# A change to a kernel

A Trainium2 kernel in raw Bass. Each change is traced through the code before it is run; then its result is given, and at the end why.

## The inputs

The reference program's inputs, by name, type and shape:

~~~text
x: float32 [64, 32, 256]
ctx_1024: float32 [64, 257, 256]
L0_xattn_Wq: float32 [256, 256]
L0_xattn_bq: float32 [256]
L0_xattn_Aq: float32 [8, 256]
L0_xattn_Bq: float32 [256, 8]
L0_xattn_Wk: float32 [256, 256]
L0_xattn_bk: float32 [256]
L0_xattn_Ak: float32 [8, 256]
L0_xattn_Bk: float32 [256, 8]
L0_xattn_Wv: float32 [256, 256]
L0_xattn_bv: float32 [256]
L0_xattn_Av: float32 [8, 256]
L0_xattn_Bv: float32 [256, 8]
L0_xattn_Wo: float32 [256, 256]
L0_xattn_bo: float32 [256]
L0_xattn_Ao: float32 [8, 256]
L0_xattn_Bo: float32 [256, 8]
L0_attn_ln1_g: float32 [256]
L0_attn_ln1_b: float32 [256]
L0_attn_ln2_g: float32 [256]
L0_attn_ln2_b: float32 [256]
L0_attn_tm_mu_k: float32 [256]
L0_attn_tm_mu_v: float32 [256]
L0_attn_tm_mu_r: float32 [256]
L0_attn_time_decay: float32 [256]
L0_attn_time_first: float32 [256]
L0_attn_Wk: float32 [256, 256]
L0_attn_Wv: float32 [256, 256]
L0_attn_Wr: float32 [256, 256]
L0_attn_Wo: float32 [256, 256]
L0_attn_router_w: float32 [256, 8]
L0_attn_cm_mu_k: float32 [8, 256]
L0_attn_cm_mu_r: float32 [8, 256]
L0_attn_eWk: float32 [8, 256, 512]
L0_attn_eWv: float32 [8, 512, 256]
L0_attn_eWr: float32 [8, 256, 256]
L0_ffn_w1s: float32 [256, 1024]
L0_ffn_w2s: float32 [256, 1024]
L0_ffn_w3s: float32 [1024, 256]
L0_ffn_W1: float32 [8, 256, 1024]
L0_ffn_W2: float32 [8, 256, 1024]
L0_ffn_W3: float32 [8, 1024, 256]
L0_ffn_Wg: float32 [256, 8]
~~~

## The kernel

This version passes the check below. Parts that the changes do not touch are left out, as marked.

~~~python
from contextlib import ExitStack
import concourse.bass as bass
from concourse import mybir
P = 128
F32 = mybir.dt.float32
BF16 = mybir.dt.bfloat16
I32 = mybir.dt.int32
U32 = mybir.dt.uint32
ALU = mybir.AluOpType
ACT = mybir.ActivationFunctionType
AX = mybir.AxisListType.X
EPS = 1e-5
# ... lines 13 to 15 left out
class Step:
    def __init__(self, trip, offset, ring):
        self.trip, self.offset, self.ring = trip, offset, ring
        self.n = trip * ring + offset
        self.slot = offset % ring
        self.lap = trip + offset // ring
    def back(self, k, count):
        s = Step(self.trip, self.offset - k, self.ring)
        return s if not isinstance(s.n, int) or 0 <= s.n < count else None
# ... lines 25 to 33 left out
def need(eng, sem, value):
    if not isinstance(value, int) or value > 0:
        eng.wait_ge(sem, value)
class Order:
    def __init__(self, eng, sem, per, step=0):
        self.eng, self.sem, self.per, self.step, self.k = eng, sem, per, step, 0
    def then(self, ins):
        ins.then_inc(self.sem, 1)
        self.k += 1
    def settle(self):
        self.eng.drain()
# ... lines 45 to 49 left out
def perceiver_block(nc, x_in, ctx_in, Wq, bq, Aq, Bq, Wk, bk, Ak, Bk, Wv, bv, Av, Bv, Wo, bo, Ao, Bo,
                    ln1_g, ln1_b, ln2_g, ln2_b, mu_k, mu_v, mu_r, decay, first, tWk, tWv, tWr, tWo,
                    router_w, cm_mu_k, cm_mu_r, eWk, eWv, eWr, w1s, w2s, w3s, W1, W2, W3, Wg, out):
    BATCH, S, D = x_in.shape
    T = ctx_in.shape[1]
    KD = D // P
    G = BATCH * S // P
# ... lines 57 to 72 left out
    with cx, nc.allow_non_contiguous_dma(reason="per-channel vectors, one element a partition"):
        def sb(name, shape, dt=F32, where=cx):
            return where.enter_context(nc.sbuf_tensor(name, shape, dt))
        def sem(name):
            return cx.enter_context(nc.semaphore(name))
# ... lines 78 to 85 left out
        a_x2 = sb("a_x2", [P, G, D])
# ... lines 87 to 95 left out
        ws12 = a_x2[:].rearrange("p c d -> p (c d)").rearrange("p (i k h) -> p i k h", i=2, k=KD)
# ... lines 97 to 102 left out
        picked = sem("picked")
        def wait_picked(pool, before, s):
            if isinstance(s.n, int):
                pool.wait_ge(picked, before + s.n + 1)
            else:
                pool.drain()
# ... lines 109 to 117 left out
        g2 = sb("g2", [P, D])
        b2 = sb("b2", [P, D])
# ... lines 120 to 125 left out
        ld_y, ld_yc, wneg_done, zero_out = (sem(n) for n in ("ld_y", "ld_yc", "wneg_done", "zero_out"))
        xs = ExitStack()
        with xs:
# ... lines 129 to 170 left out
            ld_x, ld_w, ld_l, ld_lora = (sem(n) for n in ("ld_x", "ld_w", "ld_l", "ld_lora"))
            ld_ctx = [sem(f"ld_ctx{i}") for i in range(N3)]
            const_ord = sem("const_ord")
            pe_set, dv_set, pe_wt, ac_wt = (sem(n) for n in ("pe_set", "dv_set", "pe_wt", "ac_wt"))
            pe_t0, pe_t1, pe_q, pe_v, pe_s, pe_pt, pe_o, pe_w = (sem(n) for n in (
                "pe_t0", "pe_t1", "pe_q", "pe_v", "pe_s", "pe_pt", "pe_o", "pe_w"))
            dv_t0, dv_v, dv_o, dv_w, dv_ln0, dv_ln1, dv_max = (sem(n) for n in (
                "dv_t0", "dv_v", "dv_o", "dv_w", "dv_ln0", "dv_ln1", "dv_max"))
            ac_t1, ac_q, ac_exp, ac_pt, ac_o = (sem(n) for n in ("ac_t1", "ac_q", "ac_exp", "ac_pt", "ac_o"))
            po_r0, po_r1, po_xb, po_last = (sem(n) for n in ("po_r0", "po_r1", "po_xb", "po_last"))
            CONSTS = 8
            STEPS = G + 3
            with nc.Block() as block:
                @block.sync
                def _(sp):
# ... lines 186 to 204 left out
                    sp.dma_start(g2[:], row(ln2_g)).then_inc(ld_y, 16)
                    sp.dma_start(b2[:], row(ln2_b)).then_inc(ld_y, 16)
# ... lines 207 to 216 left out
                def _(pool):
# ... lines 218 to 237 left out
                    def time_mix_constants(part):
                        if part == 0:
                            pool.wait_ge(ld_y, 16 * 7)
                            pool.wait_ge(ld_yc, 16 * 7)
                            nc.gpsimd.tensor_scalar(one_mu[:], mu[:], -1.0, 1.0, ALU.mult, ALU.add)
# ... lines 243 to 245 left out
                            for j in range(BG):
                                pool.drain()
# ... lines 248 to 250 left out
                            for k in range(KD):
                                nc.gpsimd.tensor_scalar(w_pad[:, k], w_pad[:, k], wneg[:, k:k + 1], None, ALU.add)
                            pool.drain()
                            nc.gpsimd.memset(w_pad[:, :, :, 0:1], NEG)
                        else:
                            i = part - 1
                            for k in range(KD):
                                for h, m in enumerate((mu, one_mu)):
                                    nc.gpsimd.tensor_scalar(mixed_w[:, i, k, h], mixed_w[:, i, k, 1], m[:, i, k:k + 1],
                                                            None, ALU.mult)
# ... lines 261 to 266 left out
                    def body(s):
                        a, d = s.back(0, G), s.back(3, G)
                        if a and s.back(-1, G):
                            rstd0(s.back(-1, G))
# ... lines 271 to 279 left out
                        if a:
                            pool.wait_ge(dv_ln0, s.n * 4 + 4)
                            nc.gpsimd.tensor_tensor(xz[:, s.n], xz[:, s.n], bo_b[:], ALU.add).then_inc(po_xb, 1)
# ... lines 283 to 287 left out
                def _(pe):
# ... lines 289 to 319 left out
                    def context_T(s, j):
                        if j == 0:
                            pe.wait_ge(ld_ctx[s.slot], s.lap * 16 + 16)
# ... lines 323 to 393 left out
                    def body(s):
                        a, b, c = s.back(0, G), s.back(1, G), s.back(2, G)
# ... lines 396 to 411 left out
                        if a and s.back(-1, G):
                            hidden_T(s.back(-1, G))
# ... lines 414 to 418 left out
                def _(act):
# ... lines 420 to 431 left out
                    def body(s):
                        a, b, c = s.back(0, G), s.back(1, G), s.back(2, G)
# ... lines 434 to 456 left out
                        if isinstance(s.n, int) and s.n == 0:
                            act.wait_ge(ld_yc, 16 * 7)
                            nc.scalar.activation(wneg[:], wd[:], ACT.Exp)
                            act.drain()
# ... lines 461 to 463 left out
                def _(dve):
                    dve.wait_ge(pe_set, 8)
                    for i in range(2):
                        nc.vector.tensor_scalar(lora_bT[:, 2 * i:2 * i + 2].rearrange("r i k p -> r (i k p)"),
                                                banks[i][0:R, :], LORA_SCALE, None, ALU.mult).then_inc(dv_set, 1)
                    dve.wait_ge(pe_set, 10)
                    nc.vector.tensor_copy(last_T[:].rearrange("p k b -> p (k b)"), banks[2][:, 0:KD * BATCH]).then_inc(dv_set, 1)
                    for i in range(4):
                        dve.wait_ge(pe_set, 10 + KD * (i + 1))
                        w = w_T[:, i].rearrange("p k o -> p (k o)")
                        nc.vector.tensor_tensor(w, banks[3 + i][:], w, ALU.add).then_inc(dv_set, 1)
                    def norm_stats(o, src, st, mv, var):
# ... lines 476 to 478 left out
                        o.then(nc.vector.tensor_scalar(var, mv[:, 1:2], EPS, None, ALU.add))
                    def norm_apply(o, dst, src, mv, rstd):
                        o.then(nc.vector.tensor_scalar(dst, src, mv[:, 0:1], rstd, ALU.subtract, ALU.mult))
# ... lines 482 to 496 left out
                    def body(s):
                        a, b, c, d = (s.back(k, G) for k in range(4))
                        n0 = ln0(s.back(-1, G)) if a and s.back(-1, G) else None
# ... lines 500 to 510 left out
                        if d:
                            dve.wait_ge(po_r1, d.n * 2 + 1)
                            norm_apply(n1, a_x2[:, d.n], x1[:, d.n], mv1[:, 0, d.slot], rs1[:, 0, d.slot])
                            norm_stats(n1, a_x2[:, d.n], st1[:, 1, d.slot], mv1[:, 1, d.slot], var1[:, 1, d.slot])
                        if a:
                            dve.wait_ge(pe_v, a.n + 1)
                            need(dve, pe_o, a.n - N3 + 1)
                            nc.vector.tensor_tensor(v_own[:, a.slot], bV[:, 0:D], bv_b[:], ALU.add).then_inc(dv_v, 1)
                            copy_T0(a, 2, kT[:, a.slot, 3], 512)
                        if c:
                            dve.wait_ge(pe_w, c.n * 2 + 2)
                            dve.wait_ge(po_xb, c.n + 1)
                            nc.vector.tensor_tensor(x1[:, c.n], bW[:, 0:D], xz[:, c.n], ALU.add).then_inc(dv_w, 1)
                        if d:
                            dve.wait_ge(po_r1, d.n * 2 + 2)
                            norm_apply(n1, xz[:, d.n], a_x2[:, d.n], mv1[:, 1, d.slot], rs1[:, 1, d.slot])
                            n1.close()
                        if b:
# ... lines 529 to 533 left out
                            o.then(nc.vector.tensor_scalar(o_nat[:, b.slot], bO[:, 0:D], srec[:, b.slot], None, ALU.mult))
                        if n0:
                            copy_hidden(s.back(-1, G))
                        if a:
# ... lines 538 to 540 left out
                            o.then(nc.vector.tensor_scalar(snm[:, a.slot], smx[:, a.slot], -float(D) ** -0.5, None, ALU.mult))
# ... lines 542 to 553 left out
        cm_mu = sb("cm_mu", [P, 2, E, KD], where=moe)
        logits = sb("logits", [P, G, E], where=moe)
        ld_moe = [sem(f"ld_moe{i}") for i in range(4)]
        ei_out = [sem(f"ei_out{i}") for i in range(2)]
        ys = ExitStack()
        with ys:
            def yb(name, shape, dt=F32):
                return sb(name, shape, dt, ys)
            NY = 2
            def pad(name):
                return yb(name, [P, NY, KD, BG, SP1])
            def flat(name):
                return yb(name, [P, NY, KD * P])
            z_in = yb("z_in", [P, NY, D])
            xn, kp, vp, pp, e1b, e2b, evb, aa, bb = (pad(n) for n in (
                "xn", "kp", "vp", "pp", "e1b", "e2b", "evb", "aa", "bb"))
            d1, d2, qq, d3, d4, e1, e2, e2v, e1a, e1bb, er, r_lim, rw = (flat(n) for n in (
                "d1", "d2", "qq", "d3", "d4", "e1", "e2", "e2v", "e1a", "e1bb", "er", "r_lim", "rw"))
            z3 = yb("z3", [P, NY, D])
            ei = yb("ei", [P, NY, D])
            ei_shift = yb("ei_shift", [P, NY, D])
            eiT = yb("eiT", [P, NY, KD, P])
            st3 = yb("st3", [P, NY, 6])
            mv3 = yb("mv3", [P, NY, 2])
            var3 = yb("var3", [P, NY, 1])
            rs3 = yb("rs3", [P, NY, 1])
            bZ, bKV, bR, bX, bE, bL = banks[0:6]
            y_pad = sem("y_pad")
# ... lines 582 to 593 stand in the diff
            def body_of(t, s):
                return t[:, s.slot, :, :, 1:SP1].rearrange("p k j s -> p (k j) s")
            def before(t, s):
                return t[:, s.slot, :, :, 0:S].rearrange("p k j s -> p (k j) s")
            def line(t, s):
                return t[:, s.slot].rearrange("p k j s -> p (k j s)")
            def seqs(t, s):
                return t[:, s.slot].rearrange("p (q s) -> p q s", s=S)
            with nc.Block() as block:
                @block.sync
                def _(sp):
                    sp.dma_start(ewk_sb[:], eWk.rearrange("e (k p) f -> p e k f", p=P)).then_inc(ld_moe[0], 16)
                    sp.dma_start(ewr_sb[:], eWr.rearrange("e (k p) f -> p e k f", p=P)).then_inc(ld_moe[1], 16)
                    sp.dma_start(ewv_sb[:], eWv.rearrange("e (k p) f -> p e k f", p=P)).then_inc(ld_moe[2], 16)
                    sp.dma_start(rows_e[0:1, 0:D], zero_row[:]).then_inc(zero_out, 16)
                    for i, m in enumerate((cm_mu_k, cm_mu_r)):
                        for e in range(E):
                            sp.dma_start(cm_mu[:, i, e], m[e].rearrange("(k p) -> p k", p=P)).then_inc(ld_moe[3], 16)
# ... lines 612 to 618 stand in the diff
                    sweep(sp, YSTEPS, YPEEL, NY, body, YTAIL)
                    sp.wait_ge(zero_out, 16)
                    for i in range(NY):
                        sp.wait_ge(ei_out[i], 32 * G // NY)
                @block.gpsimd
                def _(pool):
                    for t in (xn, e1b, evb, e2b, vp):
                        nc.gpsimd.memset(t[:, :, :, :, 0:1], 0.0)
                    nc.gpsimd.memset(kp[:, :, :, :, 0:1], NEG).then_inc(y_pad, 1)
                    def iota(t, pattern, channel):
                        nc.gpsimd.iota(t, pattern, base=0, channel_multiplier=channel,
                                       allow_small_or_imprecise_dtypes=True).then_inc(rt_consts, 1)
                    iota(iota_e[:], [[1, E]], 0)
                    iota(iota_bf[:], [[1, P]], 0)
                    iota(tile_bf[:], [[1, NT1]], 0)
                    iota(tile_lo[:], [[P, G]], 0)
                    iota(iota_t[:], [[1, NT1]], 0)
                    iota(chunk_id[:], [[1, G]], 0)
                    iota(part_id[:], [[0, 1]], 1)
                    nc.gpsimd.memset(ones_e[:], 1.0).then_inc(rt_consts, 1)
                    nc.gpsimd.memset(before_m[:], 1.0).then_inc(rt_consts, 1)
                    nc.gpsimd.memset(ones_m[:], 1.0).then_inc(rt_consts, 1)
                    nc.gpsimd.memset(chunk_on[:], 1.0)
                    pool.drain()
                    nc.gpsimd.memset(chunk_on[:, :, 0:1], 0.0).then_inc(rt_consts, 1)
# ... lines 644 to 650 stand in the diff
                            nc.gpsimd.tensor_tensor(seqs(d2, w), body_of(kp, w), body_of(pp, w), ALU.subtract).then_inc(po_d2, 1)
                        if v:
# ... lines 653 to 670 stand in the diff
                            pool.wait_ge(ac_e2b, w.n + 1)
                            need(pool, dv_scan, w.n - NY + 1)
                            nc.gpsimd.tensor_tensor(body_of(evb, w), body_of(e2b, w), body_of(vp, w), ALU.mult).then_inc(po_ev, 1)
                            pool.wait_ge(ac_e2, w.n + 1)
                            need(pool, dv_rw, w.n - NY + 1)
# ... lines 676 to 682 stand in the diff
                def _(pe):
                    def products(s, i):
                        for m in range(KD):
                            o = (bKV, bKV, bR)[i][:, (i % 2 * KD + m) * P:(i % 2 * KD + m + 1) * P]
                            for k in range(KD):
                                for h in range(2):
                                    last = nc.tensor.matmul(o.rearrange("p (j s) -> p j s", j=BG),
                                                            mixed_w[:, i, k, h, m * P:(m + 1) * P],
                                                            xn[:, s.slot, k, :, 1 - h:1 - h + S],
                                                            start=k == 0 and h == 0, stop=k == KD - 1 and h == 1)
                        return last
                    def body(s):
                        a, b, x, g = s.back(0, G), s.back(1, G), s.back(4, G), s.back(6, G)
                        if b:
                            pe.wait_ge(ac_z, b.n + 1)
                            need(pe, ac_kv, b.n)
                            products(b, 0)
                            products(b, 1).then_inc(pe_kv, 1)
                        if a:
                            pe.wait_ge(ac_zin, a.n + 1)
                            need(pe, ac_z, a.n)
                            for k in range(KD):
# ... lines 705 to 711 stand in the diff
                            last.then_inc(pe_e, 1)
                        if b:
                            need(pe, dv_r, b.n)
                            products(b, 2).then_inc(pe_r, 1)
                        if g:
                            pe.wait_ge(ac_ei, g.n + 1)
                            need(pe, dv_lg, g.n)
                            for k in range(KD):
                                last = nc.tensor.matmul(bL[:, 0:E], eiT[:, g.slot, k], r_w[:, k], start=k == 0, stop=k == KD - 1)
                            last.then_inc(pe_l, 1)
                        if x:
                            pe.wait_ge(dv_rw, x.n + 1)
                            need(pe, dv_x2, x.n)
                            for k in range(KD):
                                last = nc.tensor.matmul(bX[:, 0:D], rw[:, x.slot, k * P:(k + 1) * P], t_wo[:, k],
                                                        start=k == 0, stop=k == KD - 1)
                            last.then_inc(pe_x, 1)
                    sweep(pe, YSTEPS, YPEEL, NY, body, YTAIL)
                @block.scalar
                def _(act):
                    act.wait_ge(y_pad, 1)
                    def copy_in(s):
                        need(act, pe_z, s.n - NY + 1)
                        nc.scalar.activation(z_in[:, s.slot], xz[:, s.n], ACT.Copy).then_inc(ac_zin, 1)
                    def body(s):
                        a, b, w, d, g = (s.back(k, G) for k in (0, 1, 2, 5, 6))
                        if b:
                            act.wait_ge(pe_kv, b.n + 1)
                            need(act, po_e2v, b.n - NY + 1)
                            need(act, dv_qq, b.n - NY + 1)
# ... lines 742 to 751 left out
                            last.then_inc(ac_z, 1)
                        if g:
                            act.wait_ge(pe_e, g.n + 1)
                            need(act, pe_l, g.n - NY + 1)
                            nc.scalar.activation(eiT[:, g.slot].rearrange("p k t -> p (k t)"), bE[:, 0:KD * P],
                                                 ACT.Copy).then_inc(ac_ei, 1)
                        if w:
                            act.wait_ge(dv_r, w.n + 1)
                            need(act, dv_rw, w.n - NY + 1)
                            nc.scalar.activation(er[:, w.slot], r_lim[:, w.slot], ACT.Exp, scale=-1.0).then_inc(ac_r, 1)
                            need(act, dv_scan, w.n - NY + 1)
                            need(act, po_ev, w.n - NY + 1)
                            act.wait_ge(dv_d1, w.n + 1)
                            for k in range(KD):
                                last = nc.scalar.activation(e1b[:, w.slot, k, :, 1:SP1],
                                                            d1[:, w.slot, k * P:(k + 1) * P].rearrange("p (j s) -> p j s", s=S),
                                                            ACT.Exp, bias=wneg[:, k:k + 1])
                            last.then_inc(ac_e1b, 1)
                            act.wait_ge(po_d2, w.n + 1)
                            nc.scalar.activation(body_of(e2b, w), seqs(d2, w), ACT.Exp).then_inc(ac_e2b, 1)
                            act.wait_ge(dv_d3, w.n + 1)
                            need(act, po_num, w.n - NY + 1)
                            nc.scalar.activation(e1[:, w.slot], d3[:, w.slot], ACT.Exp).then_inc(ac_e1, 1)
                            act.wait_ge(po_d4, w.n + 1)
                            need(act, po_e2v, w.n - NY + 1)
                            for k in range(KD):
                                last = nc.scalar.activation(e2[:, w.slot, k * P:(k + 1) * P], d4[:, w.slot, k * P:(k + 1) * P],
                                                            ACT.Exp, bias=u_c[:, k:k + 1])
                            last.then_inc(ac_e2, 1)
# ... lines 781 to 787 stand in the diff
                    sweep(act, YSTEPS, YPEEL, NY, body, YTAIL)
                @block.vector
                def _(dve):
                    dve.wait_ge(y_pad, 1)
                    def body(s):
                        b, w, v, x, d, g = (s.back(k, G) for k in range(1, 7))
                        if w:
                            dve.wait_ge(ac_kv, w.n + 1)
                            need(dve, po_d4, w.n - NY + 1)
                            nc.vector.tensor_tensor_scan(line(pp, w), w_pad[:].rearrange("p k j s -> p (k j s)"),
                                                         line(kp, w), NEG, ALU.add, ALU.max).then_inc(dv_pp, 1)
                        if v:
                            dve.wait_ge(ac_e1b, v.n + 1)
                            dve.wait_ge(ac_e2b, v.n + 1)
                            need(dve, po_num, v.n - NY + 1)
                            nc.vector.tensor_tensor_scan(line(bb, v), line(e1b, v), line(e2b, v), 0.0, ALU.mult, ALU.add)
                            dve.wait_ge(po_ev, v.n + 1)
                            nc.vector.tensor_tensor_scan(line(aa, v), line(e1b, v), line(evb, v), 0.0, ALU.mult,
# ... lines 806 to 814 stand in the diff
                            nc.vector.tensor_tensor(seqs(d1, w), before(pp, w), body_of(pp, w), ALU.subtract).then_inc(dv_d1, 1)
                            for k in range(KD):
                                last = nc.vector.scalar_tensor_tensor(
                                    qq[:, w.slot, k * P:(k + 1) * P].rearrange("p (j s) -> p j s", s=S),
                                    kp[:, w.slot, k, :, 1:SP1], u_c[:, k:k + 1], pp[:, w.slot, k, :, 0:S], ALU.add, ALU.max)
                            last.then_inc(dv_qq, 1)
                            dve.drain()
# ... lines 822 to 831 stand in the diff
                            nc.vector.reciprocal(e1bb[:, v.slot], e1bb[:, v.slot])
                        if b:
                            dve.wait_ge(pe_r, b.n + 1)
                            need(dve, ac_r, b.n - NY + 1)
                            nc.vector.tensor_scalar(r_lim[:, b.slot], bR[:, 0:KD * P], -R_LOW, None, ALU.max).then_inc(dv_r, 1)
                        if x:
                            dve.wait_ge(pe_x, x.n + 1)
                            nc.vector.tensor_tensor(a_x2[:, x.n], bX[:, 0:D], a_x2[:, x.n], ALU.add).then_inc(dv_x2, 1)
                        if v or x:
                            dve.drain()
                        if v:
                            dve.wait_ge(po_num, v.n + 1)
                            need(dve, pe_x, v.n - NY + 1)
                            nc.vector.tensor_tensor(rw[:, v.slot], e1a[:, v.slot], e1bb[:, v.slot], ALU.mult).then_inc(dv_rw, 1)
                        if x:
                            nc.vector.bn_stats(st3[:, x.slot], a_x2[:, x.n])
                        if g:
                            dve.wait_ge(pe_l, g.n + 1)
                            nc.vector.tensor_copy(logits[:, g.n], bL[:, 0:E]).then_inc(dv_lg, 1)
                        if x:
                            dve.drain()
                            nc.vector.bn_aggr(mv3[:, x.slot], st3[:, x.slot])
# ... lines 854 to 859 stand in the diff
                def rb(name, shape, dt=F32):
                    return sb(tag + name, shape, dt, rs)
                tile_id = iota_t[:, 0:tiles]
                mx, total = rb("mx", [P, G]), rb("total", [P, G])
                pr = rb("pr", [P, G, E])
                top, at = rb("top", [P, G, 8]), rb("at", [P, G, 8], U32)
                at_f = rb("at_f", [P, choices, G])
                hot = rb("hot", [P, choices, G, E])
                mask = rb("mask", [P, G, E], BF16)
                tot_ec, run_ec, pos = rb("tot_ec", [P, E, G]), rb("run_ec", [P, E, G]), rb("pos", [P, G, E])
                cmp_eg = rb("cmp_eg", [P, E, G])
                n_tiles, t_end, base = rb("n_tiles", [P, E]), rb("t_end", [P, E]), rb("base", [P, E])
                cmp_te = rb("cmp_te", [P, tiles, E])
                te_f = rb("te_f", [P, tiles])
                prod = rb("prod", [P, choices, G, E])
                slot_f, slot_i = rb("slot_f", [P, choices, G]), rb("slot_i", [P, choices, G], I32)
                q_i, r_i = rb("q_i", [P, choices, G], I32), rb("r_i", [P, choices, G], I32)
                q_f, r_f = rb("q_f", [P, choices, G], BF16), rb("r_f", [P, choices, G], BF16)
                hot_r = rb("hot_r", [P, choices, G, P], BF16)
                hot_q = rb("hot_q", [P, choices, G, tiles], BF16)
                hot_cp = rb("hot_cp", [P, choices, G, 2, tiles], BF16)
                table_p = rb("table_p", [P, tiles])
                bC, bTab = banks[0], banks[7]
                s_mask, s_cnt, s_hot, s_tab = (sem(tag + n) for n in ("mask", "cnt", "hot", "tab"))
                if softmax:
                    s_sub, s_exp = sem(tag + "sub"), sem(tag + "exp")
                with nc.Block() as block:
                    if pool_work:
# ... lines 888 to 915 left out
                    def _(dve):
                        def step(ins):
                            dve.drain()
# ... lines 919 to 927 left out
                        if softmax:
                            step(nc.vector.reduce_max(mx[:], scores_in[:], AX))
                            nc.vector.tensor_tensor(pr[:], scores_in[:], over_e(mx[:]), ALU.subtract).then_inc(s_sub, 1)
# ... lines 931 to 933 left out
                            tt(pr[:], pr[:], over_e(total[:]), ALU.mult)
# ... lines 935 to 937 left out
                        dve.drain()
                        for c in range(G):
                            nc.vector.max_index(at[:, c], top[:, c], src[:, c])
                        dve.drain()
                        if weights is not None:
                            tt(total[:], top[:, :, 0], top[:, :, 1], ALU.add)
                            step(nc.vector.reciprocal(total[:], total[:]))
                            for k in range(choices):
                                nc.vector.tensor_tensor(weights[:, k], top[:, :, k], total[:], ALU.mult)
# ... lines 947 to 950 left out
                        if choices == 2:
                            nc.vector.tensor_tensor(mask[:], hot[:, 0], hot[:, 1], ALU.add).then_inc(s_mask, 1)
# ... lines 953 to 956 left out
                        step(nc.vector.tensor_tensor_scan(run_ec[:].rearrange("p e c -> p (e c)"),
                                                          chunk_on[:].rearrange("p e c -> p (e c)"),
                                                          tot_ec[:].rearrange("p e c -> p (e c)"), 0.0, ALU.mult, ALU.add))
                        tt(cmp_eg[:], over_g(run_ec[:, :, G - 1]), tile_lo[:].unsqueeze(1).to_broadcast([P, E, G]), ALU.is_gt)
                        step(nc.vector.reduce_sum(n_tiles[:], cmp_eg[:], AX))
                        step(nc.vector.tensor_tensor_scan(t_end[:], ones_e[:], n_tiles[:], 0.0, ALU.mult, ALU.add))
                        tt(base[:], t_end[:], n_tiles[:], ALU.subtract)
                        step(nc.vector.tensor_scalar(base[:], base[:], float(P), None, ALU.mult))
                        tt(run_ec[:], run_ec[:], tot_ec[:], ALU.subtract)
                        tt(run_ec[:], run_ec[:], over_g(base[:]), ALU.add)
                        tt(pos[:], bC[:, 0:G * E].rearrange("p (c e) -> p c e", e=E),
                           run_ec[:].rearrange("p e c -> p c e"), ALU.add)
                        tt(cmp_te[:], t_end[:].unsqueeze(1).to_broadcast([P, tiles, E]),
                           tile_id.unsqueeze(2).to_broadcast([P, tiles, E]), ALU.is_le)
                        for k in range(choices):
                            nc.vector.tensor_tensor(prod[:, k], hot[:, k], pos[:], ALU.mult)
# ... lines 973 to 987 left out
                        dve.drain()
                        for k in range(choices):
                            nc.vector.tensor_tensor(hot_r[:, k], iota_bf[:].unsqueeze(1).to_broadcast([P, G, P]),
                                                    r_f[:, k].unsqueeze(2).to_broadcast([P, G, P]), ALU.is_equal)
                            nc.vector.tensor_tensor(hot_cp[:, k, :, 0], hot_q[:, k],
                                                    chunk_id[:].unsqueeze(2).to_broadcast([P, G, tiles]), ALU.mult)
                            nc.vector.tensor_scalar(hot_cp[:, k, :, 1], hot_q[:, k], part_id[:], None,
                                                    ALU.mult).then_inc(s_hot, 1)
                        dve.wait_ge(s_tab, 1)
                        step(nc.vector.tensor_copy(table_p[:], bTab[:, tiles:2 * tiles]))
                        nc.vector.scalar_tensor_tensor(table[:], bTab[:, 0:tiles], float(P), table_p[:], ALU.mult, ALU.add)
# ... lines 999 to 1002 left out
        def add_x2():
            for c in range(0, G, 4):
                nc.gpsimd.tensor_tensor(x1[:, c:c + 4], x1[:, c:c + 4], a_x2[:, c:c + 4], ALU.add)
        routing("r1_", 2, NT1, logits, True, table1, expert1, slot1, gate, add_x2)
        ws3 = mixed_w[:].rearrange("p i k h d -> p (i k h d)")[:, 0:HC * D].rearrange("p (f d) -> p f d", d=D)
        ld_s = sem("ld_s")
        rows_y = nc.dram_tensor("rows_y", [NT1 * P, D], F32).ap()
        with ExitStack() as ms:
# ... lines 1011 to 1024 left out
            (pe_a, pe_r, pe_h, pe_y, ac_p, ac_sig, ac_relu, dv_d, dv_x, dv_sq, dv_y, po_mu, ac_wk) = (
                sem("m_" + n) for n in ("pe_a pe_r pe_h pe_y ac_p ac_sig ac_relu dv_d dv_x dv_sq dv_y "
                                        "po_mu ac_wk").split())
            got = [sem(f"m_got{i}") for i in range(NM)]
            put = [sem(f"m_put{i}") for i in range(NM)]
            MSTEPS = NT1 + 2
            with nc.Block() as block:
# ... lines 1032 to 1046 left out
                def _(pe):
                    for i in range(3):
                        pe.wait_ge(ld_moe[i], 16)
                    def body(s):
                        a, b, d = (s.back(k, NT1) for k in range(3))
                        if a:
                            pe.wait_ge(got[a.slot], a.lap * 16 + 16)
# ... lines 1054 to 1080 left out
                def _(act):
                    act.wait_ge(ld_moe[0], 16)
                    def body(s):
                        a, b = s.back(0, NT1), s.back(1, NT1)
# ... lines 1085 to 1101 left out
                def _(dve):
                    def body(s):
                        a, b, d = (s.back(k, NT1) for k in range(3))
                        if a:
                            dve.wait_ge(ac_p, a.n + 1)
                            nc.vector.tensor_tensor(diffT[:, a.slot].rearrange("p k t -> p (k t)"), bA[:, KD * P:],
                                                    prevT[:, a.slot].rearrange("p k t -> p (k t)"), ALU.subtract).then_inc(dv_d, 1)
                            dve.drain()
                            dve.wait_ge(po_mu, a.n + 1)
                            need(dve, pe_r, a.n - NM + 1)
                            for i, o in enumerate((xk, xr)):
                                for k in range(KD):
                                    last = nc.vector.scalar_tensor_tensor(o[:, a.slot, k], diffT[:, a.slot, k],
                                                                          mu_e[:, a.slot, i, k:k + 1], prevT[:, a.slot, k],
                                                                          ALU.mult, ALU.add)
                            last.then_inc(dv_x, 1)
                        if b:
                            dve.wait_ge(ac_relu, b.n + 1)
                            need(dve, pe_y, b.n - NM + 1)
                            nc.vector.tensor_tensor(hT[:, b.slot].rearrange("p f t -> p (f t)"), bH[:], h_relu[:, b.slot], ALU.mult).then_inc(dv_sq, 1)
                        if d:
                            dve.wait_ge(pe_y, d.n + 1)
                            dve.wait_ge(ac_sig, d.n + 1)
                            need(dve, put[d.slot], d.lap * 16)
                            nc.vector.tensor_tensor(y[:, d.slot], bY[:, 0:D], sig[:, d.slot], ALU.mult).then_inc(dv_y, 1)
# ... lines 1127 to 1155 left out
        c_got = [sem(f"c_got{i}") for i in range(KEPT)]
        class Geglu:
            def __init__(self, tag):
                self.pe_u, self.pe_g, self.pe_y, self.ac_g, self.dv_h, self.dv_y = (
                    sem(tag + n) for n in ("pe_u", "pe_g", "pe_y", "ac_g", "dv_h", "dv_y"))
# ... lines 1161 to 1176 left out
            def products(self, dve, u, parity):
                for half in range(2):
# ... lines 1179 to 1182 left out
                    nc.vector.tensor_tensor(hT[:, parity, half * HH:(half + 1) * HH].rearrange("p f t -> p (f t)"),
                                            bG[half][:], act_g[:, half], ALU.mult).then_inc(self.dv_h, 1)
# ... lines 1185 to 1190 left out
            def add_shared(self, dve, u, parity, chunk):
                dve.wait_ge(self.pe_y, u + 1)
                nc.vector.tensor_tensor(xz[:, chunk], bY[parity][:, 0:D], xz[:, chunk], ALU.add).then_inc(self.dv_y, 1)
        with ExitStack() as cs:
# ... lines 1195 to 1201 left out
            pe_z, pe_l, ac_z, dv_x, dv_var, dv_z, dv_l, po_r = (sem("c_" + n) for n in (
                "pe_z pe_l ac_z dv_x dv_var dv_z dv_l po_r").split())
            ge = Geglu("c_")
            got = c_got
            put = [sem(f"c_put{i}") for i in range(NC)]
            CSTEPS, CPEEL, CTAIL = G + 2, 5, 5
            with nc.Block() as block:
# ... lines 1209 to 1217 left out
                def _(pool):
                    def body(s):
                        a, b = s.back(0, G), s.back(1, G)
# ... lines 1221 to 1228 left out
                        if b:
                            pool.wait_ge(dv_var, b.n + 1)
# ... lines 1231 to 1233 left out
                def _(pe):
                    pe.wait_ge(ld_s, 16 * 4)
                    def body(s):
                        a, u, v = s.back(0, G), s.back(1, SHARED_C), s.back(2, SHARED_C)
# ... lines 1238 to 1255 left out
                def _(act):
                    def body(s):
                        a, u = s.back(0, G), s.back(1, SHARED_C)
# ... lines 1259 to 1268 left out
                def _(dve):
                    def body(s):
                        a, b, u, v = s.back(0, G), s.back(1, G), s.back(1, SHARED_C), s.back(3, SHARED_C)
                        if a:
                            dve.wait_ge(got[a.slot], a.lap * 32 + 32)
                            nc.vector.scalar_tensor_tensor(xz[:, a.n], ya[:, a.slot], gate[:, 0, bass.ds(a.n, 1)],
                                                           x1[:, a.n], ALU.mult, ALU.add)
                            dve.drain()
                            nc.vector.scalar_tensor_tensor(xz[:, a.n], yb2[:, a.slot], gate[:, 1, bass.ds(a.n, 1)],
                                                           xz[:, a.n], ALU.mult, ALU.add).then_inc(dv_x, 1)
                            dve.drain()
                            nc.vector.bn_stats(st4[:, a.slot], xz[:, a.n])
                            dve.drain()
                            nc.vector.bn_aggr(mv4[:, a.slot], st4[:, a.slot])
                            dve.drain()
                            need(dve, po_r, a.n - NC + 1)
                            nc.vector.tensor_scalar(var4[:, a.slot], mv4[:, a.slot, 1:2], EPS, None, ALU.add).then_inc(dv_var, 1)
                        if v:
                            ge.add_shared(dve, v.n, v.slot % 2, v.n)
                        if a:
                            dve.wait_ge(po_r, a.n + 1)
                            need(dve, pe_z, a.n - NC + 1)
                            need(dve, put[a.slot], a.lap * 16)
                            nc.vector.tensor_scalar(z4[:, a.slot], xz[:, a.n], mv4[:, a.slot, 0:1], rs4[:, a.slot],
                                                    ALU.subtract, ALU.mult).then_inc(dv_z, 1)
                        if u:
                            ge.products(dve, u.n, u.slot % 2)
                        if b:
                            dve.wait_ge(pe_l, b.n + 1)
                            nc.vector.tensor_copy(logits2[:, b.n], bL[:, 0:E]).then_inc(dv_l, 1)
                    sweep(dve, CSTEPS, CPEEL, NC, body, CTAIL)
        ge = Geglu("f_")
# ... lines 1301 to 1307 stand in the diff
            def fb(name, shape, dt=F32):
                return sb(name, shape, dt, fs)
            we12 = fb("we12", [P, NF, 2, KD, H])
            we3 = fb("we3", [P, NF, HC, D])
            pick = fb("pick_f", [P, NZ, 1], U32)
            zr = fb("zr", [P, NZ, D])
            zT = fb("zT_f", [P, NF, KD, P])
            yr = fb("yr", [P, NF, D])
            yg = x1
            pe_z, ac_z, e_sum, e_out = (sem("f_" + n) for n in "pe_z ac_z e_sum e_out".split())
            got_w12 = [sem(f"f_got_w12{i}") for i in range(NF)]
            got_w3 = [sem(f"f_got_w3{i}") for i in range(NF)]
            got_g = [sem(f"f_got_g{i}") for i in range(NG)]
            put = [sem(f"f_put{i}") for i in range(NF)]
            FIRST = G - KEPT
            LAST = FIRST + 2
            FPEEL, FTAIL = 5, 2
            def unit_r(s):
                return s.n + 2, s.offset % 2
            def weights_of(s):
                return s.slot % NF, s.lap * (NZ // NF) + s.slot // NF
            def unit_s(chunk):
                u = chunk - FIRST + (0 if chunk < LAST else NT2)
                return u, u % 2
            with nc.Block() as block:
                @block.sync
                def _(sp):
                    def load_w12(s):
                        e = sp.value_load(expert2[0:1, bass.ds(s.n, 1)], min_val=0, max_val=E - 1)
                        p = s.back(NF, NT2)
# ... lines 1338 to 1342 left out
                    def load_w3(s):
                        e = sp.value_load(expert2[0:1, bass.ds(s.n, 1)], min_val=0, max_val=E - 1)
                        p = s.back(NF, NT2)
# ... lines 1346 to 1349 left out
                    def body(s):
                        load_w12(s)
                        if s.back(1, NT2):
                            load_w3(s.back(1, NT2))
# ... lines 1354 to 1360 left out
                def _(pool):
# ... lines 1362 to 1371 left out
                    for c in range(G):
                        need(pool, e_sum, c - NG + 1)
                        nc.gpsimd.indirect_dma_start(out=yg[:, c], out_offset=None, in_=rows_f[:, :],
                                                     in_offset=bass.IndirectOffsetOnAxis(ap=slot2[:, 0, c:c + 1], axis=0)
                                                     ).then_inc(got_g[c % NG], 16)
                @block.tensor
                def _(pe):
                    def transpose_z(s):
                        need(pe, ac_z, s.n)
                        pe.wait_ge(got_r[s.slot], s.lap * 16 + GOT0 + 16)
# ... lines 1382 to 1384 left out
                    def down_routed(s):
                        w, lap = weights_of(s)
                        pe.wait_ge(got_w3[w], lap * 16 + 16)
                        ge.down(pe, *unit_r(s), we3[:, w])
                    def body(s):
                        before, after = s.back(1, NT2), s.back(-1, NT2)
                        pe.wait_ge(ac_z, s.n + 1)
                        w, lap = weights_of(s)
                        pe.wait_ge(got_w12[w], lap * 32 + 32)
# ... lines 1394 to 1396 left out
                        if before:
                            down_routed(before)
# ... lines 1399 to 1410 left out
                def _(act):
                    def copy_z(s):
                        act.wait_ge(pe_z, s.n + 1)
                        p = s.back(NF, NT2)
# ... lines 1415 to 1421 left out
                    def body(s):
                        ge.gelus(act, unit_r(s)[0])
                        if s.back(-1, NT2):
                            copy_z(s.back(-1, NT2))
                        if s.back(1, NT2):
                            store(s.back(1, NT2))
# ... lines 1428 to 1435 left out
                def _(dve):
# ... lines 1437 to 1441 left out
                    def body(s):
                        ge.products(dve, *unit_r(s))
                        if s.back(1, NT2):
                            take_routed(s.back(1, NT2))
                    def finish(chunks):
                        dve.drain()
                        for c in chunks:
                            dve.wait_ge(got_g[c % NG], (c // NG + 1) * 16)
                            nc.vector.tensor_tensor(xz[:, c], xz[:, c], yg[:, c], ALU.add).then_inc(e_sum, 1)
# ... lines 1451 to 1482 left out
~~~

## The check

Each version is built for the chip and then run in the instruction-level simulator with its race detector on. The run must end, and the outputs must be finite and agree with the reference within bounds. A version can fail by a data race, a semaphore race, a deadlock, NaN or inf, wrong values, a read of memory that it has not written, or a refusal by the build. The simulator fills memory that was never written with NaN and refuses most reads of bytes that still belong to an earlier tile.

## Change 1, to the kernel above

~~~diff
--- before.py
+++ after.py
@@ -582,12 +582,12 @@
             rt_consts = sem("rt_consts")
             (pe_z, pe_kv, pe_r, pe_x, pe_e, pe_l,
              ac_zin, ac_z, ac_kv, ac_r, ac_e1b, ac_e2b, ac_e1, ac_e2, ac_ei, ac_sh,
-             dv_pp, dv_d1, dv_qq, dv_d3, dv_scan, dv_rw, dv_r, dv_x2, dv_var, dv_z3, dv_lg,
-             po_d2, po_d4, po_ev, po_e2v, po_e1b, po_num, po_r3, po_ei) = (sem("y_" + n) for n in (
+             dv_pp, dv_d1, dv_qq, dv_d3, dv_scan, dv_rw, dv_r, dv_x2, dv_var, dv_ei, dv_lg,
+             po_d2, po_d4, po_ev, po_e2v, po_den, po_num, po_r3) = (sem("y_" + n) for n in (
                  "pe_z pe_kv pe_r pe_x pe_e pe_l "
                  "ac_zin ac_z ac_kv ac_r ac_e1b ac_e2b ac_e1 ac_e2 ac_ei ac_sh "
-                 "dv_pp dv_d1 dv_qq dv_d3 dv_scan dv_rw dv_r dv_x2 dv_var dv_z3 dv_lg "
-                 "po_d2 po_d4 po_ev po_e2v po_e1b po_num po_r3 po_ei").split())
+                 "dv_pp dv_d1 dv_qq dv_d3 dv_scan dv_rw dv_r dv_x2 dv_var dv_ei dv_lg "
+                 "po_d2 po_d4 po_ev po_e2v po_den po_num po_r3").split())
             YSTEPS = G + 6
             YPEEL = 8
             YTAIL = 7
@@ -612,7 +612,7 @@
                     def body(s):
                         d = s.back(5, G)
                         if d:
-                            sp.wait_ge(po_ei, d.n + 1)
+                            sp.wait_ge(dv_ei, d.n + 1)
                             sp.dma_start(rows_e[bass.ds(d.n * P, P), D:2 * D], ei[:, d.slot]).then_inc(ei_out[d.slot], 16)
                             sp.wait_ge(ac_sh, d.n + 1)
                             sp.dma_start(rows_e[bass.ds(d.n * P + 1, P), 0:D], ei_shift[:, d.slot]).then_inc(ei_out[d.slot], 16)
@@ -644,7 +644,7 @@
                     nc.gpsimd.affine_select(out=before_m[:], in_=before_m[:], compare_op=ALU.is_gt, fill=0.0, base=0,
                                             pattern=[[1, P]], channel_multiplier=-1).then_inc(rt_consts, 2)
                     def body(s):
-                        w, v, x, d = s.back(2, G), s.back(3, G), s.back(4, G), s.back(5, G)
+                        w, v, x = s.back(2, G), s.back(3, G), s.back(4, G)
                         if w:
                             need(pool, ac_e2, w.n - NY + 1)
                             pool.wait_ge(dv_pp, w.n + 1)
@@ -653,18 +653,12 @@
                             pool.wait_ge(dv_scan, v.n + 1)
                             pool.wait_ge(ac_e1, v.n + 1)
                             need(pool, dv_rw, v.n - NY + 1)
-                            nc.gpsimd.tensor_tensor(seqs(e1bb, v), seqs(e1, v), before(bb, v), ALU.mult).then_inc(po_e1b, 1)
+                            nc.gpsimd.tensor_tensor(seqs(e1bb, v), seqs(e1, v), before(bb, v), ALU.mult)
                             nc.gpsimd.tensor_tensor(seqs(e1a, v), seqs(e1, v), before(aa, v), ALU.mult)
                             pool.drain()
+                            pool.wait_ge(ac_e2, v.n + 1)
+                            nc.gpsimd.tensor_tensor(e1bb[:, v.slot], e1bb[:, v.slot], e2[:, v.slot], ALU.add).then_inc(po_den, 1)
                             nc.gpsimd.tensor_tensor(e1a[:, v.slot], e1a[:, v.slot], e2v[:, v.slot], ALU.add).then_inc(po_num, 1)
-                        if d:
-                            pool.wait_ge(dv_z3, d.n + 1)
-                            need(pool, pe_e, d.n - NY + 1)
-                            need(pool, ac_sh, d.n - NY + 1)
-                            need(pool, ei_out[d.slot], d.lap * 32)
-                            nc.gpsimd.tensor_tensor(ei[:, d.slot], z3[:, d.slot], g2[:], ALU.mult)
-                            pool.drain()
-                            nc.gpsimd.tensor_tensor(ei[:, d.slot], ei[:, d.slot], b2[:], ALU.add).then_inc(po_ei, 1)
                         if w:
                             pool.wait_ge(dv_qq, w.n + 1)
                             nc.gpsimd.tensor_tensor(seqs(d4, w), body_of(kp, w), seqs(qq, w), ALU.subtract).then_inc(po_d4, 1)
@@ -676,7 +670,7 @@
                             nc.gpsimd.tensor_tensor(seqs(e2v, w), seqs(e2, w), body_of(vp, w), ALU.mult).then_inc(po_e2v, 1)
                         if x:
                             pool.wait_ge(dv_var, x.n + 1)
-                            need(pool, dv_z3, x.n - NY + 1)
+                            need(pool, dv_ei, x.n - NY + 1)
                             nc.gpsimd.tensor_tensor(rs3[:, x.slot], var3[:, x.slot], eps_pow[:], ALU.pow).then_inc(po_r3, 1)
                     sweep(pool, YSTEPS, YPEEL, NY, body, YTAIL)
                 @block.tensor
@@ -705,7 +699,7 @@
                                 last = nc.tensor.transpose(bZ[:, k * P:(k + 1) * P], z_in[:, a.slot, k * P:(k + 1) * P], ident[:])
                             last.then_inc(pe_z, 1)
                         if g:
-                            pe.wait_ge(po_ei, g.n + 1)
+                            pe.wait_ge(dv_ei, g.n + 1)
                             need(pe, ac_ei, g.n)
                             for k in range(KD):
                                 last = nc.tensor.transpose(bE[:, k * P:(k + 1) * P], ei[:, g.slot, k * P:(k + 1) * P], ident[:])
@@ -781,7 +775,7 @@
                         if s.back(-1, G):
                             copy_in(s.back(-1, G))
                         if d:
-                            act.wait_ge(po_ei, d.n + 1)
+                            act.wait_ge(dv_ei, d.n + 1)
                             need(act, ei_out[d.slot], d.lap * 32)
                             nc.scalar.activation(ei_shift[:, d.slot], ei[:, d.slot], ACT.Copy, scale=keep[:]).then_inc(ac_sh, 1)
                     copy_in(Step(0, 0, NY))
@@ -806,9 +800,11 @@
                                                          ALU.add).then_inc(dv_scan, 1)
                         if d:
                             dve.wait_ge(po_r3, d.n + 1)
-                            need(dve, po_ei, d.n - NY + 1)
-                            nc.vector.tensor_scalar(z3[:, d.slot], a_x2[:, d.n], mv3[:, d.slot, 0:1], rs3[:, d.slot],
-                                                    ALU.subtract, ALU.mult).then_inc(dv_z3, 1)
+                            need(dve, pe_e, d.n - NY + 1)
+                            need(dve, ac_sh, d.n - NY + 1)
+                            need(dve, ei_out[d.slot], d.lap * 32)
+                            nc.vector.scalar_tensor_tensor(ei[:, d.slot], z3[:, d.slot], rs3[:, d.slot], b2[:],
+                                                           ALU.mult, ALU.add).then_inc(dv_ei, 1)
                         if w:
                             dve.drain()
                             need(dve, ac_e1b, w.n - NY + 1)
@@ -822,10 +818,7 @@
                             need(dve, ac_e1, w.n - NY + 1)
                             nc.vector.tensor_tensor(seqs(d3, w), before(pp, w), seqs(qq, w), ALU.subtract).then_inc(dv_d3, 1)
                         if v:
-                            dve.wait_ge(po_e1b, v.n + 1)
-                            dve.wait_ge(ac_e2, v.n + 1)
-                            nc.vector.tensor_tensor(e1bb[:, v.slot], e1bb[:, v.slot], e2[:, v.slot], ALU.add)
-                            dve.drain()
+                            dve.wait_ge(po_den, v.n + 1)
                             dve.wait_ge(ac_r, v.n + 1)
                             nc.vector.scalar_tensor_tensor(e1bb[:, v.slot], er[:, v.slot], 1.0, e1bb[:, v.slot], ALU.add, ALU.mult)
                             dve.drain()
@@ -854,6 +847,8 @@
                             dve.drain()
                             need(dve, po_r3, x.n - NY + 1)
                             nc.vector.tensor_scalar(var3[:, x.slot], mv3[:, x.slot, 1:2], EPS, None, ALU.add).then_inc(dv_var, 1)
+                            nc.vector.scalar_tensor_tensor(z3[:, x.slot], a_x2[:, x.n], mv3[:, x.slot, 0:1], g2[:],
+                                                           ALU.subtract, ALU.mult)
                     sweep(dve, YSTEPS, YPEEL, NY, body, YTAIL)
         def routing(tag, choices, tiles, scores_in, softmax, table, tile_expert, slot_of, weights, pool_work=None, unit=None):
             with ExitStack() as rs:
@@ -1301,7 +1296,7 @@
         routing("r2_", 1, NT2, logits2, False, table2, expert2, slot2, None, None, ge)
         with ExitStack() as fs:
             NF = 2
-            NG = 4
+            NG = 5
             NZ = 4
             got_r, GOT0 = c_got, G // KEPT * 32
             assert NZ == KEPT and NZ % NF == 0
~~~

### Trace

1. The diff, hunk by hunk.
 - Names: `dv_z3`, `po_ei`, `po_e1b` go; `dv_ei`, `po_den` come. Unpacking and string change alike.
 - sync: the `rows_e` store waits on `dv_ei`.
 - pool `body`: `d` goes from the tuple.
 - pool `v`: the first `e1bb` multiply loses its increment; a wait on `ac_e2` and an in-place `e1bb + e2` with `po_den` are added. The pool `d` block (`z3*g2`, drain, `+b2`) goes.
 - pool `x`: `rs3` waits on `dv_ei` instead of `dv_z3`.
 - tensor, scalar: `po_ei` becomes `dv_ei`.
 - vector `d`: now `ei = z3*rs3 + b2`, with the pool's three reuse waits.
 - vector `v`: the add of `e2` and a drain go; a wait on `po_den` replaces two waits.
 - vector `x`: `z3 = (a_x2 - mean)*g2` is added after `var3`.
 - Last phase: `NG` goes from 4 to 5.

2. Names and arithmetic. Both lists carry the same 37 or so names in the same order. Is the new formula the same function? Before: (a_x2 − mean)·rs3, times g2, plus b2. After: (a_x2 − mean)·g2, times rs3, plus b2. Equal up to rounding. `mv3[:, x.slot, 0:1]` and `rs3[:, d.slot]` are [P, 1] scalars, and `g2`, `b2`, `z3`, `ei`, `a_x2` are SBUF float32 tensors of [P, D]. The operand forms match other `scalar_tensor_tensor` calls.

3. Who writes `g2` and `b2` before the vector engine reads them? The loads increment `ld_y` in the attention block, where the pool executes `pool.wait_ge(ld_y, 16 * 7)`. The readers are in a later `nc.Block()`. The old pool reads in this block also had no wait here, and the vector engine enters the same block after the earlier one has ended. The printed lines show no later writer of `g2` or `b2`.

4. `e1bb` on the pool. Trip s=3, v.n=0, slot 0: wait `dv_scan`≥1, `ac_e1`≥1, multiply to `e1bb`, multiply to `e1a`, `pool.drain()`, wait `ac_e2`≥1, add in place with `po_den`=1. The drain separates the write from the in-place read. The vector engine then waits `po_den`≥1 and `ac_r`≥1. Rewriting the slot at v.n=2 needs `dv_rw`≥1, and `rw` is the last reader of the old value. Ordered.

5. Can `e2` be overwritten under its new reader? ScalarE writes e2 for w.n=2 at s=4 after `po_d4`≥3. The pool reads e2[0] for v.n=0 at s=3. At s=4 the pool runs v.n=1, whose `pool.drain()` stands before d4 of w.n=2. So `po_d4`=3 follows the completed read of slot 0. For the last w.n=G−1 the pool has v.n=G−2 in the same trip, so a drain stands there too. Closed. `bb`, read by the first multiply, is released by `po_num` after the same drain, which covers the lost `po_e1b`.

6. Is there a cycle? The vector `d` at trip s (n=s−5) needs `pe_e`≥s−6, supplied by the tensor engine's g at trip s−1; `ac_sh`≥s−6, supplied by ScalarE at trip s−2; and `po_r3`≥s−4, supplied by the pool's x at trip s−1. That pool x needs `dv_ei`≥s−6, which the vector engine has given by trip s−2. `po_den` for v.n=s−3 needs `dv_scan` of the same trip, which stands earlier on the vector queue, and `ac_e2` of trip s−1. All edges point backwards, so no cycle appears.

7. Reuse of `ei`, `rs3`, `z3`. `ei[d.slot]` is rewritten after `pe_e`, `ac_sh` and the store's `ei_out` at d.lap*32: all three readers are covered. `rs3` is rewritten after `dv_ei`≥x.n−1, its only reader being ei of x.n−2. `z3[x.slot]` is written at trip x.n+4, while the read of chunk x.n−2 sat in trip x.n+3, with vector drains between.

8. `z3` from writer to reader. The old writer incremented `dv_z3` and the pool waited on it. Now both are on the vector queue. Writer, last in trip s: `nc.vector.scalar_tensor_tensor(z3[:, x.slot], a_x2[:, x.n], ...)`, with no increment and nothing after it. Reader in trip s+1, where d.n equals that x.n: `nc.vector.scalar_tensor_tensor(ei[:, d.slot], z3[:, d.slot], rs3[:, d.slot], b2[:], ...)`. What stands between?
 Trip s=4 writes z3[0] for x.n=0. Trip s=5: w.n=3 waits `ac_kv` and perhaps `po_d4`, then scans pp; v.n=2 waits `ac_e1b`, `ac_e2b`, `po_num`, scans bb, waits `po_ev`, scans aa. Then `d`: `po_r3`≥1 and the reuse waits, which for d.n=0 are not emitted where the value is not positive. Then ei reads z3[0]. The first `dve.drain()` of the trip is in the following `w` block, after the read.

9. Does `po_r3` cover it? The pool raises `po_r3` after `dv_var`, and `dv_var` is attached to `var3`, the instruction just before z3. Its arrival says var3 completed and nothing about z3. The other waits (`ac_kv`, `po_d4`, `ac_e1b`, `ac_e2b`, `po_num`, `po_ev`) rest on vector work of chunks issued before z3. The reuse waits concern earlier ei values.
 The tail is barer: x.n=G−1 at s=G+3, then at s=G+4 w and v are absent, and ei follows z3 with only waits between.

10. Is queue order enough? The Trainium skill's "VectorE: DVE Perf Modes" page states that the engine's pipeline flush does not make a same-engine read-after-write safe, and measures stale reads without a semaphore or an intervening op. In the peeled trips scans do intervene, so silicon might read right there; the race detector judges ordering. This kernel puts a drain between the other such pairs here, among them `bn_stats` to `bn_aggr`, `bn_aggr` to `var3`, `e1bb` to `reciprocal`. The z3 to ei pair has none. `sweep` is left out, but trips 4 and 5 are within `YPEEL` = 8.

11. `NG`=5. Gather c waits `e_sum`≥c−4, and its semaphore is `got_g[c % 5]`; `finish` waits (c//5+1)*16. For c=5: the gather needs `e_sum`≥1, then `got_g[0]`≥32. At most one gather is in flight per semaphore if sums run in chunk order. `yg` is `x1`, one column per chunk, so no ring slot is shared. Closed.

12. Weighing. The `e1bb` move, the reuse waits and `NG` close. The unordered write and read of z3 on the vector engine occurs for every chunk on every schedule, first at trips 4 and 5, before any output exists. The forecast is a reported data race on `z3`.

Verdict before the run: it fails with a data race (chance of passing: 6 in 100).

### Result

The version failed with a data race.

~~~text
RaceCondition: Single-core race (core 0)
READ(z3) without proper synchronization with prior op WRITE(z3) which is DVE instruction #377, but this READ is only synchronized with DVE instructions through #376.
Prior Instruction I-3708 : DVE TensorScalarPtr out=[dt.float32@z3_set:[[512, 128], [1, 256]]] in=[dt.float32@a_x2_set:[[4096, 128], [1, 256]], dt.float32@mv3_set:[[4, 128], [1, 1]], dt.float32@g2_set:[[256, 128], [1, 256]]] op0=AluOpType.subtract reverse0=False op1=AluOpType.mult reverse1=False apply_transpose=False is_tensor_scalar_addr=False is_scalar_tensor_tensor=True is_tensor_tensor_scan=False negate_second_output=False 
Current Instruction I-3719 : DVE TensorScalarPtr wait:S[y_po_r3]>=1 out=[dt.float32@ei_set:[[512, 128], [1, 256]]] in=[dt.float32@z3_set:[[512, 128], [1, 256]], dt.float32@rs3_set:[[2, 128], [1, 1]], dt.float32@b2_set:[[256, 128], [1, 256]]] op0=AluOpType.mult reverse0=False op1=AluOpType.add reverse1=False apply_transpose=False is_tensor_scalar_addr=False is_scalar_tensor_tensor=True is_tensor_tensor_scan=False negate_second_output=False  update:S[y_dv_ei]++1
~~~

## Trying a fix

Steps 8 to 10 found this. I-3708 is the `z3` write, DVE #377, without a semaphore update; I-3719 is the `ei` read, whose wait `y_po_r3`>=1 proves DVE only through #376, consistent with `var3`. A drain before the read covers every trip, tail included.

~~~diff
--- before.py
+++ after.py
@@ -800,4 +800,5 @@
                                                          ALU.add).then_inc(dv_scan, 1)
                         if d:
+                            dve.drain()
                             dve.wait_ge(po_r3, d.n + 1)
                             need(dve, pe_e, d.n - NY + 1)
~~~

The drain follows the `z3` write of the previous trip and precedes its read in the peeled trips, the rolled ones and the tail. It changes no semaphore count, allocates nothing and waits only for earlier vector work, so it closes no cycle. The remaining risk is a fault hidden behind the first one: `e2` reuse, the `ei` readers, or `NG` = 5 against left-out lines of the last phase. The printed orderings of these hold, so a pass is likely. Chance of passing: 88 in 100.

The patched version passed the check.

The run confirms that one `dve.drain()` ahead of the `ei` read clears the report and that no other fault lay behind it in the check; the patched version was not run on a chip. It cures the fault and keeps the whole change. Where `d` and `w` both hold, the `w` block's drain also stays. The printed lines show no other such place.

## Why change 1 failed

The deciding rule is in the skill page "VectorE: DVE Perf Modes": order on the vector queue alone does not make a read after write safe, so the reader needs a completion that covers the writer itself. Before the change, `dv_z3` was attached to the `z3` write and the pool waited on it before reading, which protected the pair.

Chip harm is unclear (not run): the skill page says one intervening vector operation removed the stale reads, and scans intervene in trip 5, but in trips G+3 and G+4, where `w` and `v` are absent, nothing but waits separates the pair.

The trace in hindsight. Steps 8 and 9 decided it: no drain between the two trips' instructions, and a `po_r3` that proves nothing about `z3`. The run bears both out.

Step 2's count is off: "the same 37 or so names". After the change each list holds 6 + 10 + 11 + 7 = 34 names; before it there were 35. The lists do match each other, so nothing turned on it.

Step 3 leaned on the printed lines showing no later writer of `g2` and `b2`. The patched version keeps the vector reads of `g2` and `b2`, the `e1bb` move and `NG`=5, which settles those doubts for the check.

To carry over. When a change moves a consumer onto its producer's vector queue and drops their semaphore, look between the two, also across the trip boundary, for a drain or for a wait that rests on the completion of the producer or of a later vector instruction. A wait that rests only on the instruction before the producer does not cover it.
